# A change to a kernel

A Trainium2 kernel in raw Bass. Each change is traced through the code before it is run; then its result is given, and at the end why.

## The inputs

The reference program's inputs, by name, type and shape:

~~~text
L0_attn_x: float32 [1, 2048, 512]
L0_attn_Win: float32 [64, 512]
L0_attn_bin: float32 [64]
L0_attn_ln1_w: float32 [4, 64]
L0_attn_ln1_b: float32 [4, 64]
L0_attn_phz_re: float32 [4, 64]
L0_attn_phz_im: float32 [4, 64]
L0_attn_lc_re: float32 [4, 64]
L0_attn_lc_im: float32 [4, 64]
L0_attn_sc_lin: float32 [4, 64]
L0_attn_ln2_w: float32 [4, 64]
L0_attn_ln2_b: float32 [4, 64]
L0_attn_W1: float32 [4, 256, 64]
L0_attn_b1: float32 [4, 256]
L0_attn_W2: float32 [4, 64, 256]
L0_attn_b2: float32 [4, 64]
L0_attn_lnl_w: float32 [64]
L0_attn_lnl_b: float32 [64]
L0_attn_Wout: float32 [512, 64]
L0_attn_bout: float32 [512]
L0_ffn_codebook: float32 [8192, 8]
L0_ffn_idx_gate: int32 [1376, 64]
L0_ffn_idx_up: int32 [1376, 64]
L0_ffn_idx_down: int32 [512, 172]
~~~

## The kernel

This version passes the check below. Parts that the changes do not touch are left out, as marked.

~~~python
from contextlib import ExitStack
import numpy as np
import concourse.bass as bass
from concourse import mybir
F32 = mybir.dt.float32
F32R = mybir.dt.float32r
I32 = mybir.dt.int32
U16 = mybir.dt.uint16
ALU = mybir.AluOpType
ACT = mybir.ActivationFunctionType
P = 128
EPS = 1e-5
TINY = 1e-30
LN1_W, LN1_B, SC_LIN, LN2_W, LN2_B, B2, PHZ_RE, PHZ_IM, LC_RE, LC_IM, B1 = range(11)
PER_LAYER = 12
COS_C, SIN_C, DECAY, STATE0, B1P = 12, 13, 14, 15, 16
LAYER_COLS = 18
def build(nc, a, out):
    L, D = a["L0_attn_ln1_w"].shape
    T, V = a["L0_attn_x"].shape[1:]
    FF = a["L0_attn_W1"].shape[1]
    CB, CS = a["L0_ffn_codebook"].shape
    INNER = a["L0_ffn_idx_gate"].shape[0]
    C = 512
    NC = T // C
    NT = T // P
    TPC = C // P
    KT = V // P
    FK = FF // P
    FULL = INNER // P
    REST = INNER - FULL * P
    JG = V // CS
    JD = P // CS
    JH = JG // 2
    JP = JG + JH
    GROUPS = JP // JD
    QUADS = JP // 4
    TILES = FULL + 1
    PICKED = TILES - 1
    LOW = 512
    LT = LOW // P
    HIGH = CB // LOW
    SHARES = (6, 4)
    TURN_DOWN = (8, 6)
    FIRST_DOWN = 8
    EXTRA = 16
    JE = JP - EXTRA
    AHEAD = 4
    NL = L * PER_LAYER
    LNL_W, LNL_B, BIN, ROWS = NL, NL + 1, NL + 2, NL + 3
# ... lines 51 to 54 left out
    parts = nc.dram_tensor("index_parts", (PICKED + 1, 2, JP, P), U16).ap()
    with ctx:
        def sb(name, shape, dt=F32, where=ctx):
            return where.enter_context(nc.sbuf_tensor(name, shape, dt))
        def sem(name):
            return ctx.enter_context(nc.semaphore(name))
        bank = [ctx.enter_context(nc.psum_tensor(f"bank{i}", [P, 512], F32)) for i in range(8)]
# ... lines 62 to 65 left out
        stage_down = [sb(f"stage_down{b}", [P, KT, P]) for b in range(2)]
        idx_gate = [sb(f"idx_gate{b}", [P, JH], I32) for b in range(2)]
        idx_down = [sb(f"idx_down{b}", [P, KT, JD], I32) for b in range(2)]
        stage_more = sb("stage_more", [P, JE * CS])
        idx_more = sb("idx_more", [P, JE], I32)
        stats = sb("stats", [P, NT, 6])
        mv = sb("mv", [P, NT, 2])
# ... lines 73 to 75 left out
        eps = sb("eps", [P, 1])
        book = [sb(f"book{p}", [P, LT, CS * HIGH], F32R) for p in range(2)]
        adder = sb("adder", [P, 2 * P - CS], F32R)
        low_of = sb("low_of", [P, LT])
        high_of = sb("high_of", [P, 1])
        with attn_ctx:
            def at(name, shape, dt=F32):
                return sb(name, shape, dt, attn_ctx)
# ... lines 84 to 90 left out
            woutt = at("woutt", [D + 1, V])
            book_in = at("book_in", [P, HIGH, LT, CS])
            adder_in = at("adder_in", [P, 2 * P - CS])
            iota_low = at("iota_low", [P, LT], I32)
            iota_m = at("iota_m", [P, 1], I32)
# ... lines 96 to 103 left out
            sinp = at("sinp", [P, L, 10])
            small = at("small", [P, 12, L])
            sgn = at("sgn", [P, 1])
            perm = at("perm", [P, P])
            dup_ident = at("dup_ident", [P, D])
            centre = at("centre", [D, P])
            mean_p = at("mean_p", [P, P])
            mean_d = at("mean_d", [D, P])
            turn = at("turn", [P, P])
            turn_a = at("turn_a", [P, P])
            scale_add = at("scale_add", [P, D])
            w1_in = at("w1_in", [P, L * FK, D])
            w2_in = at("w2_in", [D, L, FF])
            win_in = at("win_in", [D, V])
            wout_in = at("wout_in", [P, KT, D])
            w1t_all = at("w1t_all", [D, L, FF])
            w2t_all = at("w2t_all", [P, L, FK, D])
            w1t = at("w1t", [D, FF])
            w2t = at("w2t", [P, FK, D])
            wint = at("wint", [P, KT, D])
            bout_row = at("bout_row", [1, V])
        xt, tabq, tmp = ff, g, xn
        high_f, low_f = (b[:, :, :].rearrange("p c n -> p (c n)")[:, 0:(PICKED + 1) * JP] for b in (sq, rs))
        high_i, low_i = (b[:, :, :].bitcast(I32).rearrange("p c n -> p (c n)")[:, 0:(PICKED + 1) * JP] for b in (sq, rs))
        picked_idx = high_i.rearrange("p (k j) -> p k j", k=PICKED + 1)
        x1t_lo = sb("x1t_lo", [P, KT, T], F32R)
        wg = [sb(f"wg{b}", [P, 2, KT, P], F32R) for b in range(2)]
        wu = [sb(f"wu{b}", [P, 2, KT, P], F32R) for b in range(2)]
        wd = [sb(f"wd{b}", [P, 2, V], F32R) for b in range(2)]
        prod = sb("prod", [P, 2, C])
        act_hi = sb("act_hi", [P, 2, T], F32R)
        act_lo = sb("act_lo", [P, 2, T], F32R)
        one_hot = [sb(f"one_hot{b}", [P, LT, 4 * P], F32R) for b in range(2)]
        chosen = [sb(f"chosen{b}", [P, 2, 4 * P], F32R) for b in range(2)]
        bc = [sb(f"bc{b}", [P, 2, 4 * P], U16) for b in range(4)]
        sem_names = """gate_index_in0 gate_index_in1 down_index_in0 down_index_in1 gate_in0 gate_in1 down_in0 down_in1
            x_in0 x_in1 x_in2 x_in3 rows_in w_in bout_in consts_made masks_made turned_w turned_x x_kept h_made bout_made
            cols_made phase_sqrt phase_tanh q_made mag_made link b1_sum b1_made layer_cols w_copied
            centred squared averaged rooted normed silu_made rotated scanned damped mixed h_mid normed2
            spread ff_made ff_back last_normed attn_out x_added aggregated rstd_made shift_made warmed x1_made x1_turned x1_hi x1_lo
            turned_stage w_hi w_lo gate_made up_made gate_silu product act_hi_made act_lo_made
            down_made down_added out_normed stored h_sum book_in idx_in idx_cleared idx_split parts_turned
            parts_kept parts_out bc_in0 bc_in1 bc_in2 bc_in3 one_hot_made candidates chosen_made more_in idx_more_in more_turned more_hi more_lo summed picked_kept iotas_made book_made w_kept eps_made means_made bout_sum
            stage_claimed spread_claimed rows_claimed lay_kept turn_begun turned_back stats_made""".split()
        s = {n: sem(n) for n in sem_names}
        ROW_DMAS = 10 + FK + 3
        def quads_before(n, slot):
            return slot if n is None else n * QUADS + slot + EXTRA // 4
        block = ctx.enter_context(nc.Block())
        @block.sync
        def _(sp):
            ig, iu = a["L0_ffn_idx_gate"], a["L0_ffn_idx_up"]
            idn = a["L0_ffn_idx_down"].rearrange("(q p) j -> p q j", p=P)
            last = FULL * P
            def gate_index(b, k, waited):
                if waited is not None:
                    sp.wait_ge(s[f"gate_in{b}"], waited * (16 * JH))
                    sp.sem_inc(s["rows_claimed"], 1)
                sp.dma_start(idx_gate[b][:, :], ig[bass.ds(k * P, P), JH:JG]).then_inc(s[f"gate_index_in{b}"], 16)
            def down_index(b, k, waited):
                if waited is not None:
                    sp.wait_ge(s[f"down_in{b}"], waited * (16 * KT * JD))
                    sp.sem_inc(s["rows_claimed"], 1)
                sp.dma_start(idx_down[b][:, :, :], idn[:, :, bass.ds(k * JD, JD)]).then_inc(s[f"down_index_in{b}"], 16)
            def spread_parts(n, slots):
                for slot in slots:
                    sp.wait_ge(s["chosen_made"], quads_before(n, slot) - 3)
                    sp.sem_inc(s["spread_claimed"], 1)
                    src = parts[bass.ds(n, 1), :, 4 * slot:4 * slot + 4, :].rearrange("o m j p -> o m (j p)").to_broadcast([P, 2, 4 * P])
                    sp.dma_start(bc[slot % 4][:, :, :], src).then_inc(s[f"bc_in{slot % 4}"], 16)
            sp.dma_start(idx_more[:, 0:JG], iu[0:P, :]).then_inc(s["idx_more_in"], 16)
            sp.dma_start(idx_more[:, JG:JE], ig[0:P, 0:JH - EXTRA]).then_inc(s["idx_more_in"], 16)
            per_layer = ["L0_attn_ln1_w", "L0_attn_ln1_b", "L0_attn_sc_lin", "L0_attn_ln2_w", "L0_attn_ln2_b", "L0_attn_b2",
                         "L0_attn_phz_re", "L0_attn_phz_im", "L0_attn_lc_re", "L0_attn_lc_im"]
            for n, name in enumerate(per_layer):
                sp.dma_start(rows[n:NL:PER_LAYER, :].rearrange("l (o d) -> l o d", o=2),
                             a[name].rearrange("l (o d) -> l o d", o=1).to_broadcast([L, 2, D])).then_inc(s["rows_in"], 16)
            for k in range(FK):
                sp.dma_start(rows[B1 + k:NL:PER_LAYER, :], a["L0_attn_b1"][:, k * P:(k + 1) * P]).then_inc(s["rows_in"], 16)
            for n, name in ((LNL_W, "L0_attn_lnl_w"), (LNL_B, "L0_attn_lnl_b"), (BIN, "L0_attn_bin")):
                sp.dma_start(rows[n:n + 1, :].rearrange("r (o d) -> r o d", o=2),
                             a[name].rearrange("(r o d) -> r o d", r=1, o=1).to_broadcast([1, 2, D])).then_inc(s["rows_in"], 16)
            sp.dma_start(picked_idx[:, 0:PICKED - 1, 0:JG], iu[P:last, :].rearrange("(k p) j -> p k j", p=P)).then_inc(s["idx_in"], 16)
            sp.dma_start(picked_idx[:, 0:PICKED - 1, JG:JP], ig[P:last, 0:JH].rearrange("(k p) j -> p k j", p=P)).then_inc(s["idx_in"], 16)
            for b in range(2):
                gate_index(b, b, None)
                down_index(b, b, None)
            sp.wait_ge(s["idx_cleared"], 2)
            sp.dma_start(picked_idx[:, PICKED, 0:EXTRA], ig[0:P, JH - EXTRA:JH]).then_inc(s["idx_in"], 16)
            sp.dma_start(picked_idx[0:REST, PICKED - 1, 0:JG], iu[last:INNER, :]).then_inc(s["idx_in"], 16)
            sp.dma_start(picked_idx[0:REST, PICKED - 1, JG:JP], ig[last:INNER, 0:JH]).then_inc(s["idx_in"], 16)
            for half in range(2):
                sp.dma_start(book_in[:, 8 * half:8 * half + 8, :, :],
                             a["L0_ffn_codebook"][half * CB // 2:(half + 1) * CB // 2, :].rearrange("(h k p) e -> p h k e", k=LT, p=P)
                             ).then_inc(s["book_in"], 16)
            for k in range(PICKED + 1):
                sp.wait_ge(s["parts_kept"], k + 1)
                sp.dma_start(parts[k].rearrange("m j p -> j m p"), parts_t[:, k, :, :]).then_inc(s["parts_out"], 16)
            sp.wait_ge(s["parts_out"], 16 * (PICKED + 1))
            sp.wait_ge(s["last_normed"], NC)
            for slot in range(EXTRA // 4):
                src = parts[PICKED:PICKED + 1, :, 4 * slot:4 * slot + 4, :].rearrange("o m j p -> o m (j p)").to_broadcast([P, 2, 4 * P])
                sp.dma_start(bc[slot % 4][:, :, :], src).then_inc(s[f"bc_in{slot % 4}"], 16)
            with sp.Fori(0, FULL // 2 - 1) as i:
                for b in range(2):
                    turned = TURN_DOWN[b] + 5
# ... lines 210 to 212 left out
                    down_index(b, 2 * i + 2 + b, i + 1)
                    spread_parts(2 * i + b, range(turned, QUADS))
            spread_parts(PICKED - 2, range(4))
            sp.wait_ge(s["gate_in0"], (FULL // 2) * (16 * JH))
            sp.dma_start(idx_gate[0][0:REST, :], ig[last:INNER, JH:JG]).then_inc(s["gate_index_in0"], 16)
            spread_parts(PICKED - 2, range(4, TURN_DOWN[0] + 5))
            sp.wait_ge(s["down_in0"], (FULL // 2) * (16 * KT * JD))
            sp.dma_start(idx_down[0][:, :, 0:REST // CS], idn[:, :, FULL * JD:]).then_inc(s["down_index_in0"], 16)
            spread_parts(PICKED - 2, range(TURN_DOWN[0] + 5, QUADS))
            spread_parts(PICKED - 1, range(QUADS))
            for t in range(NT):
                sp.wait_ge(s["out_normed"], t + 1)
                sp.dma_start(y_out[:, t, :], x[:, t, :]).then_inc(s["stored"], 16)
            sp.wait_ge(s["stored"], 16 * NT)
        @block.gpsimd
        def _(pool):
            pool.memset(ident[:, :], 0.0).then_inc(s["consts_made"], 1)
            pool.memset(perm[:, :], 0.0).then_inc(s["consts_made"], 1)
            pool.memset(dup_ident[:, :], 0.0).then_inc(s["consts_made"], 1)
            pool.wait_ge(s["consts_made"], 3)
            pool.affine_select(out=ident[:, :], in_=ident[:, :], compare_op=ALU.not_equal, fill=1.0, base=0,
                               pattern=[[-1, P]], channel_multiplier=1).then_inc(s["masks_made"], 1)
            for base, m in ((-D, perm), (D, perm), (0, dup_ident), (-D, dup_ident)):
                if base == D or (base == -D and m is dup_ident):
                    pool.wait_ge(s["masks_made"], 2 if m is perm else 4)
                pool.affine_select(out=m[:, :], in_=m[:, :], compare_op=ALU.not_equal, fill=1.0, base=base,
                                   pattern=[[-1, m.shape[1]]], channel_multiplier=1).then_inc(s["masks_made"], 1)
            pool.memset(adder_in[:, :], 0.0).then_inc(s["consts_made"], 1)
            pool.wait_ge(s["consts_made"], 4)
            block8 = adder_in[:, P - CS:P]
            pool.memset(block8, 1.0).then_inc(s["consts_made"], 1)
            pool.iota(iota_low[:, :], pattern=[[P, LT]], base=0, channel_multiplier=1).then_inc(s["iotas_made"], 1)
            pool.iota(iota_m[:, :], pattern=[[0, 1]], base=0, channel_multiplier=1).then_inc(s["iotas_made"], 1)
            pool.wait_ge(s["consts_made"], 5)
            pool.affine_select(out=block8, in_=block8, compare_op=ALU.is_ge, fill=0.0, base=0,
                               pattern=[[-HIGH, CS]], channel_multiplier=1).then_inc(s["masks_made"], 1)
            pool.wait_ge(s["masks_made"], 6)
            pool.affine_select(out=block8, in_=block8, compare_op=ALU.is_ge, fill=0.0, base=HIGH - 1,
                               pattern=[[HIGH, CS]], channel_multiplier=-1).then_inc(s["masks_made"], 1)
            def gather(dst, idx, sm):
                pool.indirect_dma_start(dst, None, a["L0_ffn_codebook"],
                                        bass.IndirectOffsetOnAxis(ap=idx, axis=0)).then_inc(sm, 16)
            def gather_gate(b, n):
                for j in range(JH):
                    gather(stage_gate[b][0:n, j * CS:(j + 1) * CS], idx_gate[b][0:n, j:j + 1], s[f"gate_in{b}"])
            def gather_down(b, jd):
                for q in range(KT):
                    for j in range(jd):
                        gather(stage_down[b][:, q, j * CS:(j + 1) * CS], idx_down[b][:, q, j:j + 1], s[f"down_in{b}"])
            def may_gather(index_in, arrived, turned):
                pool.wait_ge(s[index_in], arrived)
                pool.wait_ge(s["turned_stage"], turned)
                pool.sem_inc(s["stage_claimed"], 1)
            pool.wait_ge(s["idx_more_in"], 32)
            for j in range(JE):
                gather(stage_more[:, j * CS:(j + 1) * CS], idx_more[:, j:j + 1], s["more_in"])
            with pool.Fori(0, FULL // 2) as i:
                for b in range(2):
                    k = 2 * i + b
                    k = 2 * i + b
                    may_gather(f"gate_index_in{b}", i * 16 + 16, 2 * k - 3 + AHEAD)
                    gather_gate(b, P)
                    may_gather(f"down_index_in{b}", i * 16 + 16, 2 * k - 2 + AHEAD)
                    gather_down(b, JD)
            may_gather("gate_index_in0", (FULL // 2) * 16 + 16, 2 * FULL - 3 + AHEAD)
            gather_gate(0, REST)
            may_gather("down_index_in0", (FULL // 2) * 16 + 16, 2 * FULL - 2 + AHEAD)
            gather_down(0, REST // CS)
        @block.scalar
        def _(act):
            def load_x(c):
                act.dma_start(x[:, c * TPC:(c + 1) * TPC, :], x_in[:, c * TPC:(c + 1) * TPC, :]).then_inc(s[f"x_in{c}"], 16)
            load_x(0)
            act.dma_start(win_in[:, :], a["L0_attn_Win"]).then_inc(s["w_in"], 16)
            act.dma_start(w1_in[:, :, :], a["L0_attn_W1"].rearrange("l (k p) d -> p (l k) d", p=P)).then_inc(s["w_in"], 16)
            act.dma_start(w2_in[:, :, :], a["L0_attn_W2"].rearrange("l d f -> d l f")).then_inc(s["w_in"], 16)
            act.dma_start(wout_in[:, :, :], a["L0_attn_Wout"].rearrange("(k p) d -> p k d", p=P)).then_inc(s["w_in"], 16)
            act.dma_start(bout_row[:, :], a["L0_attn_bout"].rearrange("(o v) -> o v", o=1)).then_inc(s["bout_in"], 16)
            for c in range(1, NC):
                load_x(c)
            def keep_x(t):
                act.wait_ge(s["turned_x"], t + 1)
                c = t // TPC
                if c >= 2:
                    act.wait_ge(s["h_sum"], c - 1)
                act.activation(xt[:, c % 2 * 2:c % 2 * 2 + 2, :, (t % TPC) * P:(t % TPC + 1) * P],
                               bank[4 + t % 4][:, :].rearrange("p (a b n) -> p a b n", a=2, b=2), ACT.Copy).then_inc(s["x_kept"], 1)
            def keep_h(c):
                act.wait_ge(s["h_sum"], c + 1)
                act.activation(h[:, c * C:(c + 1) * C], bank[c][0:D, :], ACT.Identity, bias=last_cols[0:D, 2:3]).then_inc(s["h_made"], 1)
            for t in range(TPC):
                keep_x(t)
            act.wait_ge(s["q_made"], 1)
            act.activation(small[:, 8, :], small[:, 7, :], ACT.Sqrt).then_inc(s["phase_sqrt"], 1)
            for t in range(TPC, 2 * TPC):
                keep_x(t)
            act.wait_ge(s["mag_made"], 1)
            act.activation(cols[:, :, DECAY], small[:, 9, :], ACT.Tanh).then_inc(s["phase_tanh"], 1)
            act.wait_ge(s["cols_made"], 1)
            keep_h(0)
            for c in range(2, NC):
                for t in range(c * TPC, (c + 1) * TPC):
                    keep_x(t)
                keep_h(c - 1)
            keep_h(NC - 1)
            for k in range(PICKED + 1):
                act.wait_ge(s["parts_turned"], k + 1)
                act.activation(parts_t[:, k, :, :], bank[4 + k % 4][0:JP, 0:2 * P].rearrange("j (m p) -> j m p", m=2),
                               ACT.Copy).then_inc(s["parts_kept"], 1)
            def root(dst, src):
                return act.activation(dst, src, ACT.Abs_reciprocal_sqrt, bias=eps[0:dst.shape[0], :])
            act.sem_inc(s["warmed"], AHEAD)
            act.wait_ge(s["eps_made"], 1)
            with act.Fori(0, L) as l:
                act.wait_ge(s["warmed"], l + AHEAD)
# ... lines 328 to 339 left out
                act.wait_ge(s["h_made"], l * NC + NC)
                act.wait_ge(s["w_kept"], 5)
                act.activation(w1t[:, :], w1t_all[:, bass.ds(l, 1), :].rearrange("d o f -> d (o f)"), ACT.Copy).then_inc(s["w_copied"], 1)
                act.activation(w2t[:, :, :].rearrange("p k d -> p (k d)"),
# ... lines 344 to 361 left out
            def keep_x1(t):
                act.wait_ge(s["x1_turned"], t + 1)
                act.activation(x1t_hi[:, :, t * P:(t + 1) * P], bank[4 + t % 4][:, :].rearrange("p (k n) -> p k n", k=KT),
                               ACT.Copy).then_inc(s["x1_hi"], 1)
            def normalize(t, shifted, signal):
                act.wait_ge(s["shift_made"], shifted)
                act.activation(x[:, t, :], x[:, t, :], ACT.Identity, bias=shift[:, t:t + 1], scale=rstd[:, t:t + 1]).then_inc(s[signal], 1)
# ... lines 369 to 376 left out
            def keep_picked(b, n, g):
                act.wait_ge(s["summed"], quads_before(n, 4 * g + 4))
                w, q = (wu[b], g) if g < KT else (wg[b], g - KT)
                act.activation(w[:, :, q, :], bank[3][:, 0:2 * P].rearrange("p (m n) -> p m n", m=2), ACT.Copy).then_inc(s["picked_kept"], 1)
            def gate_hi(b, k, n):
                act.wait_ge(s["turned_stage"], 2 * k + 1 + AHEAD)
                act.activation(wg[b][:, 0, 2:KT, 0:n], bank[0][:, 0:2 * P].rearrange("p (k n) -> p k n", k=2)[:, :, 0:n],
                               ACT.Copy).then_inc(s["w_hi"], 1)
            def down_hi(b, k, n):
                act.wait_ge(s["turned_stage"], 2 * k + 2 + AHEAD)
                act.activation(wd[b][0:n, 0, :], bank[2][0:n, :], ACT.Copy).then_inc(s["w_hi"], 1)
            def silu(b, k, n, c):
                act.wait_ge(s["gate_made"], NC * k + c + 1)
                act.wait_ge(s["act_lo_made"], NC * k + c - 1 + AHEAD)
                act.activation(prod[0:n, c % 2, :], bank[0][0:n, :], ACT.Silu).then_inc(s["gate_silu"], 1)
            def product_hi(b, k, n, c):
                act.wait_ge(s["product"], NC * k + c + 1 + AHEAD)
                act.activation(act_hi[0:n, b, c * C:(c + 1) * C], prod[0:n, c % 2, :], ACT.Copy).then_inc(s["act_hi_made"], 1)
            act.sem_inc(s["picked_kept"], AHEAD - 1)
            act.sem_inc(s["gate_silu"], AHEAD)
            act.wait_ge(s["more_turned"], 1)
            act.activation(wu[0][:, 0, :, :], bank[1][:, :].rearrange("p (k n) -> p k n", k=KT), ACT.Copy).then_inc(s["more_hi"], 1)
            act.wait_ge(s["more_turned"], 2)
            act.activation(wg[0][:, 0, 0, :], bank[2][:, 0:P], ACT.Copy).then_inc(s["more_hi"], 1)
            act.wait_ge(s["summed"], EXTRA // 4)
            act.activation(wg[0][:, :, 1, :], bank[3][:, 0:2 * P].rearrange("p (m n) -> p m n", m=2), ACT.Copy).then_inc(s["picked_kept"], 1)
            with act.Fori(0, FULL // 2) as i:
                for b in range(2):
                    k = 2 * i + b
                    gate_hi(b, k, P)
                    for slot in range(QUADS):
                        if slot % 4 == 0 and slot:
                            keep_picked(1 - b, k, slot // 4 - 1)
                        c, share = divmod(slot, SHARES[b])
                        if c < NC and share == SHARES[b] // 2:
                            silu(b, k, P, c)
                        if 1 <= c <= NC and share == 1:
                            product_hi(b, k, P, c - 1)
                        if slot == TURN_DOWN[b]:
# ... lines 416 to 419 left out
            def out_roots(c):
                act.wait_ge(s["aggregated"], NT + (c + 1) * TPC)
                tiles = slice(c * TPC, (c + 1) * TPC)
                root(rstd[:, tiles], mv[:, tiles, 1:2].rearrange("p t o -> p (t o)")).then_inc(s["rstd_made"], 1)
            gate_hi(0, FULL, REST)
            for c in range(NC):
                silu(0, FULL, REST, c)
                product_hi(0, FULL, REST, c)
                if c == 0:
                    down_hi(0, FULL, REST)
                if c == NC - 2:
                    out_roots(0)
# ... lines 432 to 437 left out
        def _(pe):
            def mm(dst, lhs, rhs, start=True, stop=True):
                return pe.matmul(dst, lhs, rhs, start=start, stop=stop)
            pe.sem_inc(s["turned_stage"], AHEAD)
            pe.wait_ge(s["masks_made"], 1)
            pe.wait_ge(s["rows_in"], 16 * ROW_DMAS)
            pe.transpose(bank[0][:, 0:ROWS], rows[:, :], ident[0:ROWS, 0:ROWS]).then_inc(s["turned_w"], 1)
            def turn_x(t):
                if t % TPC == 0:
                    pe.wait_ge(s[f"x_in{t // TPC}"], 16)
                if t >= 4:
                    pe.wait_ge(s["x_kept"], t - 3)
                for k in range(KT):
                    last = pe.transpose(bank[4 + t % 4][:, k * P:(k + 1) * P], x[:, t, k * P:(k + 1) * P], ident[:, :])
                last.then_inc(s["turned_x"], 1)
            def h_in(c):
                pe.wait_ge(s["x_kept"], (c + 1) * TPC)
                if c == 0:
                    pe.wait_ge(s["w_kept"], 5)
                    pe.wait_ge(s["b1_made"], 1)
                for k in range(KT):
                    last = mm(bank[c][0:D, :], wint[:, k, :], xt[:, c % 2 * 2 + k // 2, k % 2, :], k == 0, k == KT - 1)
                last.then_inc(s["h_sum"], 1)
# ... lines 461 to 470 left out
            last.then_inc(s["turned_w"], 1)
            pe.wait_ge(s["w_kept"], 2)
            for k in range(KT):
                last = pe.transpose(bank[1][:, k * D:(k + 1) * D], win_in[:, k * P:(k + 1) * P], ident[0:D, 0:D])
# ... lines 475 to 480 left out
            pe.wait_ge(s["cols_made"], 1)
            pe.wait_ge(s["w_kept"], 5)
            for m in range(L * FK):
                last = mm(bank[0][:, m:m + 1], w1t_all[:, m // FK, (m % FK) * P:(m % FK + 1) * P], cols[0:D, m // FK, LN2_B:LN2_B + 1])
            last.then_inc(s["b1_sum"], 1)
            mm(bank[3][0:1, :], last_cols[0:D, 1:2], woutt[0:D, :]).then_inc(s["bout_sum"], 1)
            h_in(0)
            for c in range(2, NC):
# ... lines 489 to 494 left out
            for k in range(PICKED + 1):
                if k < 4:
                    pe.wait_ge(s["x_kept"], NT)
                else:
                    pe.wait_ge(s["parts_kept"], k - 3)
                for m, part in enumerate((low_f, high_f)):
                    last = pe.transpose(bank[4 + k % 4][0:JP, m * P:(m + 1) * P], part[:, k * JP:(k + 1) * JP], ident[:, :])
                last.then_inc(s["parts_turned"], 1)
            pe.wait_ge(s["parts_kept"], PICKED + 1)
            pe.wait_ge(s["means_made"], 3)
            pe.wait_ge(s["h_made"], NC)
            with pe.Fori(0, L) as l:
# ... lines 507 to 542 left out
            def turn_x1(t):
                pe.wait_ge(s["x1_made"], t + 1)
                if t >= 4:
                    pe.wait_ge(s["x1_lo"], t - 3)
                for k in range(KT):
                    last = pe.transpose(bank[4 + t % 4][:, k * P:(k + 1) * P], x[:, t, k * P:(k + 1) * P], ident[:, :])
                last.then_inc(s["x1_turned"], 1)
# ... lines 550 to 557 left out
            def exact3(dst, w, v, start, stop):
                mm(dst, w[0], v[0], start, False)
                mm(dst, w[0], v[1], False, False)
                return mm(dst, w[1], v[0], False, stop)
            def candidates(n, slot):
                done = quads_before(n, slot)
                pe.wait_ge(s["one_hot_made"], done + 1)
                if n is not None or slot >= 2:
                    pe.wait_ge(s["chosen_made"], done - 1)
                for m in range(2):
                    for q in range(LT):
                        last = mm(bank[4 + 2 * (slot % 2) + m][:, :], book[m][:, q, :], one_hot[slot % 2][:, q, :], q == 0, q == LT - 1)
                last.then_inc(s["candidates"], 1)
            def add_up(n, slot):
                pe.wait_ge(s["chosen_made"], quads_before(n, slot) + 1)
                if n is not None and slot % 4 == 0:
                    pe.wait_ge(s["picked_kept"], n * GROUPS + slot // 4 + AHEAD)
                for jj in range(4):
                    j = slot % 4 * 4 + jj
                    last = mm(bank[3][:, 0:2 * P].rearrange("p (m n) -> p m n", m=2), adder[:, P - CS - CS * j:2 * P - CS - CS * j],
                              chosen[slot % 2][:, :, jj * P:(jj + 1) * P], j == 0, j == JD - 1)
                last.then_inc(s["summed"], 1)
            def turn_gate(b, i, k, n):
                pe.wait_ge(s["gate_silu"], NC * k + AHEAD)
                pe.wait_ge(s[f"gate_in{b}"], i * (16 * JH) + 16 * JH)
                for q in range(2):
                    last = pe.transpose(bank[0][:, q * P:q * P + n], stage_gate[b][0:n, q * P:(q + 1) * P], ident[0:n, 0:n])
                last.then_inc(s["turned_stage"], 1)
            def turn_down(b, i, n):
                if b == 0:
                    pe.wait_ge(s["down_added"], NT * i + AHEAD)
                pe.wait_ge(s[f"down_in{b}"], i * (16 * KT * JD) + 16 * KT * (n // CS))
                for q in range(KT):
                    last = pe.transpose(bank[2][0:n, q * P:(q + 1) * P], stage_down[b][:, q, 0:n], ident[:, :])
                last.then_inc(s["turned_stage"], 1)
            def hidden(b, k, n, c, share, shares):
                tok = slice(c * C, (c + 1) * C)
                count = 2 * KT * 3
                for m in range(share * count // shares, (share + 1) * count // shares):
                    is_up, (q, part) = m // (KT * 3), divmod(m % (KT * 3), 3)
                    first, last = m % (KT * 3) == 0, m % (KT * 3) == KT * 3 - 1
                    w, dst, made, read = (wu[b], 1, "up_made", "product") if is_up else (wg[b], 0, "gate_made", "gate_silu")
                    if m == 0 and c == 0:
                        pe.wait_ge(s["picked_kept"], k * GROUPS + AHEAD)
                        pe.wait_ge(s["w_hi"], 2 * k + 1)
                        pe.wait_ge(s["w_lo"], 2 * k + 1)
                    if first:
                        pe.wait_ge(s[read], NC * k + c + AHEAD)
                    done = mm(bank[dst][0:n, :], w[:, part // 2, q, 0:n], (x1t_hi, x1t_lo, x1t_hi)[part][:, q, tok], first, last)
                    if last:
                        done.then_inc(s[made], 1)
            def down(i, k, n, tiles, t, banks):
                if t == 0:
                    pe.wait_ge(s["w_hi"], 2 * k + 2)
                    pe.wait_ge(s["w_lo"], 2 * k + 2)
                if t % TPC == 0:
                    pe.wait_ge(s["act_hi_made"], NC * k + t // TPC + 1)
                    pe.wait_ge(s["act_lo_made"], NC * k + t // TPC + 1 + AHEAD)
                if t >= len(banks):
                    pe.wait_ge(s["down_added"], NT * i + t + 1 - len(banks) + AHEAD)
                tok = slice(t * P, (t + 1) * P)
                for b in range(tiles):
                    last = exact3(bank[banks[t % len(banks)]][:, :], (act_hi[0:n, b, tok], act_lo[0:n, b, tok]),
                                  (wd[b][0:n, 0, :], wd[b][0:n, 1, :]), b == 0, b == tiles - 1)
                last.then_inc(s["down_made"], 1)
            pe.wait_ge(s["x_added"], NT)
            pe.wait_ge(s["more_in"], 16 * JE)
            for dst, first, count in ((1, 0, KT), (2, KT, 1)):
                for q in range(count):
                    last = pe.transpose(bank[dst][:, q * P:(q + 1) * P], stage_more[:, (first + q) * P:(first + q + 1) * P], ident[:, :])
                last.then_inc(s["more_turned"], 1)
            for slot in range(EXTRA // 4 + 1):
                if slot < 2:
                    pe.wait_ge(s["x1_lo"], NT - 2 + 2 * slot)
                if slot < EXTRA // 4:
                    candidates(None, slot)
                if slot:
                    add_up(None, slot - 1)
            pe.wait_ge(s["more_hi"], 2)
            pe.wait_ge(s["more_lo"], 2)
            with pe.Fori(0, FULL // 2) as i:
                for b in range(2):
                    k = 2 * i + b
                    for slot in range(QUADS + 1):
                        if slot < QUADS:
                            candidates(k, slot)
                        if slot == 0:
                            turn_gate(b, i, k, P)
                        if 0 < slot < QUADS:
                            add_up(k, slot - 1)
                        if 1 <= slot <= NC * SHARES[b]:
                            c, share = divmod(slot - 1, SHARES[b])
                            hidden(b, k, P, c, share, SHARES[b])
                        if slot == TURN_DOWN[b]:
                            turn_down(b, i, P)
                        if b and 0 <= slot - FIRST_DOWN < NT:
                            down(i, k, P, 2, slot - FIRST_DOWN, (2,))
                        if slot == QUADS:
                            add_up(k, slot - 1)
            turn_gate(0, FULL // 2, FULL, REST)
            for c in range(NC + 1):
                if c < NC:
                    hidden(0, FULL, REST, c, 0, 1)
                if c == 0:
                    turn_down(0, FULL // 2, REST)
                else:
                    for t in range((c - 1) * TPC, c * TPC):
                        down(FULL // 2, FULL, REST, 1, t, (2, 4, 5, 6))
        @block.vector
        def _(v):
            chained = [0]
            def link(ins):
                chained[0] += 1
                ins.then_inc(s["link"], 1)
                v.wait_ge(s["link"], chained[0])
            def tt(o, x0, x1, op):
                return v.tensor_tensor(o, x0, x1, op)
            v.sem_inc(s["act_lo_made"], AHEAD)
            v.sem_inc(s["product"], AHEAD)
            v.sem_inc(s["down_added"], AHEAD)
            v.memset(picked_idx[REST:P, PICKED - 1, :], 0).then_inc(s["idx_cleared"], 1)
            v.memset(picked_idx[:, PICKED, EXTRA:JP], 0).then_inc(s["idx_cleared"], 1)
            v.memset(eps[:, :], EPS).then_inc(s["eps_made"], 1)
            v.memset(mean_p[:, :], 1.0 / P).then_inc(s["means_made"], 1)
            v.memset(mean_d[:, :], 1.0 / D).then_inc(s["means_made"], 1)
            v.memset(hn[D:D + 1, :], 1.0)
            v.memset(sgn[0:D, :], 1.0)
# ... lines 685 to 690 left out
            v.tensor_scalar(centre[:, 0:D], ident[0:D, 0:D], -1.0 / D, None, ALU.add)
            v.tensor_scalar(centre[:, D:P], ident[0:D, 0:D], -1.0 / D, None, ALU.add).then_inc(s["means_made"], 1)
            v.wait_ge(s["turned_w"], 1)
            v.tensor_copy(cols[:, :, 0:PER_LAYER], bank[0][:, 0:NL].rearrange("p (l k) -> p l k", l=L))
# ... lines 695 to 697 left out
            S = [small[:, n, :] for n in range(12)]
# ... lines 699 to 718 left out
            v.wait_ge(s["turned_w"], 2)
            v.tensor_copy(w1t_all[:, 0:2, :].rearrange("d l f -> d (l f)"), bank[1][0:D, :]).then_inc(s["w_kept"], 1)
            v.wait_ge(s["turned_w"], 3)
            v.tensor_copy(w1t_all[:, 2:4, :].rearrange("d l f -> d (l f)"), bank[2][0:D, :]).then_inc(s["w_kept"], 1)
            v.wait_ge(s["turned_w"], 4)
            v.tensor_copy(w2t_all[:, :, :, :].rearrange("p l k d -> p (l k d)"), bank[3][:, :]).then_inc(s["w_kept"], 1)
            v.wait_ge(s["turned_w"], 5)
            v.tensor_copy(wint[:, :, :].rearrange("p k d -> p (k d)"), bank[1][:, 0:KT * D]).then_inc(s["w_kept"], 1)
            v.wait_ge(s["turned_w"], 6)
            v.tensor_copy(woutt[0:D, :], bank[2][0:D, :]).then_inc(s["w_kept"], 1)
            v.wait_ge(s["phase_sqrt"], 1)
            tt(S[9], S[2], S[8], ALU.mult).then_inc(s["mag_made"], 1)
            link(v.reciprocal(S[3], S[8]))
            def unit(k, x0, y0):
                tt(S[0], x0, x0, ALU.mult)
                link(tt(S[1], y0, y0, ALU.mult))
                link(tt(S[4], S[0], S[1], ALU.add))
                link(v.tensor_scalar(S[0], S[4], -0.5, 1.5, ALU.mult, ALU.add))
                tt(cosp[:, :, k], x0, S[0], ALU.mult)
                link(tt(sinp[:, :, k], y0, S[0], ALU.mult))
# ... lines 739 to 742 left out
            v.tensor_tensor(cols[:, :, B1P:B1P + FK], cols[:, :, B1:B1 + FK], bank[0][:, 0:L * FK].rearrange("p (l k) -> p l k", l=L),
                            ALU.add).then_inc(s["b1_made"], 1)
            v.wait_ge(s["bout_sum"], 1)
            v.wait_ge(s["bout_in"], 16)
            tt(woutt[D:D + 1, :], bank[3][0:1, :], bout_row[:, :], ALU.add).then_inc(s["bout_made"], 1)
# ... lines 748 to 774 left out
            with v.Fori(0, L) as l:
                v.wait_ge(s["h_made"], l * NC + NC)
                v.tensor_copy(tab_l[:, :], tab[:, bass.ds(l, 1), :].rearrange("p o c -> p (o c)"))
                v.tensor_copy(lay[:, :], cols[:, bass.ds(l, 1), :].rearrange("p o c -> p (o c)")).then_inc(s["lay_kept"], 1)
                v.wait_ge(s["lay_kept"], l + 1)
                v.tensor_scalar(turn_a[:, :], perm[:, :], lay[:, SIN_C:SIN_C + 1], None, ALU.mult).then_inc(s["turn_begun"], 1)
                v.tensor_scalar(scale_add[:, :], dup_ident[:, :], lay[:, SC_LIN:SC_LIN + 1], None, ALU.mult)
                v.wait_ge(s["turn_begun"], l + 1)
                v.scalar_tensor_tensor(turn[:, :], ident[:, :], lay[:, COS_C:COS_C + 1], turn_a[:, :], ALU.mult, ALU.add
                                       ).then_inc(s["layer_cols"], 1)
# ... lines 785 to 787 left out
                for c in range(NC):
                    v.wait_ge(s["silu_made"], l * NC + c + 1)
                    tt(xn[:, c, :], sq[:, c, :], tab_l[:, :], ALU.mult).then_inc(s["turned_back"], 1)
                    v.wait_ge(s["turned_back"], l * NC + c + 1)
                    if c:
                        v.wait_ge(s["rotated"], l * (NC - 1) + c)
                    state = bank[4 + c - 1][:, 0:1] if c else lay[:, STATE0:STATE0 + 1]
                    v.tensor_tensor_scan(g[:, c, :], lay[:, DECAY:DECAY + 1].to_broadcast([P, C]), xn[:, c, :], state,
                                         ALU.mult, ALU.add).then_inc(s["scanned"], 1)
# ... lines 797 to 806 left out
                for c in range(NC):
                    v.wait_ge(s["ff_back"], l * NC + c + 1)
                    hc = h[:, c * C:(c + 1) * C]
                    v.scalar_tensor_tensor(hc, bank[c][0:D, :], lay[0:D, B2:B2 + 1], hc, ALU.add, ALU.add).then_inc(s["h_made"], 1)
            v.wait_ge(s["iotas_made"], 2)
            v.wait_ge(s["masks_made"], 7)
            v.wait_ge(s["book_in"], 32)
# ... lines 814 to 817 left out
            for q in range(LT):
                link(v.tensor_copy(book[0][:, q, :].rearrange("p (e h) -> p h e", e=CS), book_in[:, :, q, :]))
                tt(book[1][:, q, :].rearrange("p (e h) -> p h e", e=CS), book_in[:, :, q, :],
                   book[0][:, q, :].rearrange("p (e h) -> p h e", e=CS).bitcast(F32), ALU.subtract).then_inc(s["book_made"], 1)
            for c in range(NC):
                v.wait_ge(s["rooted"], L * 2 * NC + c + 1)
                v.scalar_tensor_tensor(hn[0:D, c * C:(c + 1) * C], bank[c][0:D, :], last_cols[0:D, 0:1], rs[0:D, c, :],
                                       ALU.mult, ALU.mult).then_inc(s["last_normed"], 1)
            def measure(t, n):
                v.bn_stats(stats[:, t, :], x[:, t, :]).then_inc(s["stats_made"], 1)
                v.wait_ge(s["stats_made"], n + 1)
                v.bn_aggr(mv[:, t, :], stats[:, t, :]).then_inc(s["aggregated"], 1)
            def make_shift(first, n, roots):
                v.wait_ge(s["rstd_made"], roots)
                tiles = slice(first, first + n)
                v.scalar_tensor_tensor(shift[:, tiles], mv[:, tiles, 0:1].rearrange("p t o -> p (t o)"), -1.0, rstd[:, tiles],
                                       ALU.mult, ALU.mult).then_inc(s["shift_made"], 1)
            def keep_lo(t):
                v.wait_ge(s["x1_hi"], t + 1)
                tt(x1t_lo[:, :, t * P:(t + 1) * P], bank[4 + t % 4][:, :].rearrange("p (k n) -> p k n", k=KT),
                   x1t_hi[:, :, t * P:(t + 1) * P].bitcast(F32), ALU.subtract).then_inc(s["x1_lo"], 1)
            def one_hots(n, slot):
                v.wait_ge(s[f"bc_in{slot % 4}"], 16 if n is None else n * (16 * QUADS // 4) + 16 * (slot // 4) + 32)
                if n is not None or slot >= 2:
                    v.wait_ge(s["candidates"], quads_before(n, slot) - 1)
                for q in range(LT):
                    last = v.tensor_scalar(one_hot[slot % 2][:, q, :], bc[slot % 4][:, 0, :], low_of[:, q:q + 1], None,
                                           ALU.is_equal)
                last.then_inc(s["one_hot_made"], 1)
            for t in range(NT + 4):
                if t == NT + 1:
# ... lines 849 to 859 left out
            def choose(n, slot):
                v.wait_ge(s["candidates"], quads_before(n, slot) + 1)
                if n is not None or slot >= 2:
                    v.wait_ge(s["summed"], quads_before(n, slot) - 1)
                for m in range(2):
                    last = v.scalar_tensor_tensor(chosen[slot % 2][:, m, :], bc[slot % 4][:, 1, :], high_of[:, 0:1],
                                                  bank[4 + 2 * (slot % 2) + m][:, :], ALU.is_equal, ALU.mult)
                last.then_inc(s["chosen_made"], 1)
            def gate_lo(b, k, n):
                v.wait_ge(s["w_hi"], 2 * k + 1)
                tt(wg[b][:, 1, 2:KT, 0:n], bank[0][:, 0:2 * P].rearrange("p (k n) -> p k n", k=2)[:, :, 0:n],
                   wg[b][:, 0, 2:KT, 0:n].bitcast(F32), ALU.subtract).then_inc(s["w_lo"], 1)
            def down_lo(b, k, n):
                v.wait_ge(s["w_hi"], 2 * k + 2)
                tt(wd[b][0:n, 1, :], bank[2][0:n, :], wd[b][0:n, 0, :].bitcast(F32), ALU.subtract).then_inc(s["w_lo"], 1)
            def product(b, k, n, c):
                v.wait_ge(s["up_made"], NC * k + c + 1)
                v.wait_ge(s["gate_silu"], NC * k + c + 1 + AHEAD)
                pc = prod[0:n, c % 2, :]
                tt(pc, pc, bank[1][0:n, :], ALU.mult).then_inc(s["product"], 1)
            def product_lo(b, k, n, c):
                v.wait_ge(s["act_hi_made"], NC * k + c + 1)
                tok = slice(c * C, (c + 1) * C)
                tt(act_lo[0:n, b, tok], prod[0:n, c % 2, :], act_hi[0:n, b, tok].bitcast(F32), ALU.subtract).then_inc(s["act_lo_made"], 1)
            def add_down(i, t, banks):
                v.wait_ge(s["down_made"], NT * i + t + 1)
                tt(x[:, t, :], x[:, t, :], bank[banks[t % len(banks)]][:, :], ALU.add).then_inc(s["down_added"], 1)
            choose(None, 0)
            one_hots(None, 2)
            v.wait_ge(s["more_hi"], 1)
            tt(wu[0][:, 1, :, :], bank[1][:, :].rearrange("p (k n) -> p k n", k=KT), wu[0][:, 0, :, :].bitcast(F32), ALU.subtract
               ).then_inc(s["more_lo"], 1)
            choose(None, 1)
            one_hots(None, 3)
            v.wait_ge(s["more_hi"], 2)
            tt(wg[0][:, 1, 0, :], bank[2][:, 0:P], wg[0][:, 0, 0, :].bitcast(F32), ALU.subtract).then_inc(s["more_lo"], 1)
            choose(None, 2)
            choose(None, 3)
# ... lines 898 to 927 left out
            for c in range(NC + 1):
# ... lines 929 to 933 left out
                else:
                    for t in range((c - 1) * TPC, c * TPC):
                        add_down(FULL // 2, t, (2, 4, 5, 6))
                        v.wait_ge(s["down_added"], NT * (FULL // 2) + t + 1 + AHEAD)
                        measure(t, NT + t)
                if c >= 2:
                    make_shift((c - 2) * TPC, TPC, NT + c - 1)
            make_shift((NC - 1) * TPC, TPC, NT + NC)
_INS = ["L0_attn_x", "L0_attn_Win", "L0_attn_bin", "L0_attn_ln1_w", "L0_attn_ln1_b", "L0_attn_phz_re", "L0_attn_phz_im",
# ... lines 943 to 945 left out
def kernel(**inputs):
# ... lines 947 to 950 left out
    for name in _INS:
        array = np.ascontiguousarray(inputs[name])
        arrays[f"in_{name}"] = array
        args[name] = nc.dram_tensor(f"in_{name}", array.shape, mybir.dt.from_np(array.dtype), kind="ExternalInput").ap()
    shape = inputs["L0_attn_x"].shape
    out = nc.dram_tensor("out_x", shape, F32, kind="ExternalOutput").ap()
# ... lines 957 to 960 left out
~~~

## The check

Each version is built for the chip and then run in the instruction-level simulator with its race detector on. The run must end, and the outputs must be finite and agree with the reference within bounds. A version can fail by a data race, a semaphore race, a deadlock, NaN or inf, wrong values, a read of memory that it has not written, or a refusal by the build. The simulator fills memory that was never written with NaN and refuses most reads of bytes that still belong to an earlier tile.

## Change 1, to the kernel above

~~~diff
--- before.py
+++ after.py
@@ -252,12 +252,21 @@
             def gather(dst, idx, sm):
                 pool.indirect_dma_start(dst, None, a["L0_ffn_codebook"],
                                         bass.IndirectOffsetOnAxis(ap=idx, axis=0)).then_inc(sm, 16)
-            def gather_gate(b, n):
+            def landed(sm, base, m, ahead, step):
+                if m >= ahead and m % step == 0:
+                    pool.wait_ge(s[sm], base + 16 * (m - ahead + 1) if ahead else base + 16 * m)
+            def gather_gate(b, n, base):
+                ahead, step = ((0, 8), (2, 1))[b]
                 for j in range(JH):
+                    if j:
+                        landed(f"gate_in{b}", base, j, ahead, step)
                     gather(stage_gate[b][0:n, j * CS:(j + 1) * CS], idx_gate[b][0:n, j:j + 1], s[f"gate_in{b}"])
-            def gather_down(b, jd):
+            def gather_down(b, jd, base):
+                ahead, step = ((4, 1), (0, 4))[b]
                 for q in range(KT):
                     for j in range(jd):
+                        if q or j:
+                            landed(f"down_in{b}", base, q * jd + j, ahead, step)
                         gather(stage_down[b][:, q, j * CS:(j + 1) * CS], idx_down[b][:, q, j:j + 1], s[f"down_in{b}"])
             def may_gather(index_in, arrived, turned):
                 pool.wait_ge(s[index_in], arrived)
@@ -265,19 +274,21 @@
                 pool.sem_inc(s["stage_claimed"], 1)
             pool.wait_ge(s["idx_more_in"], 32)
             for j in range(JE):
+                if j:
+                    landed("more_in", 0, j, 3, 1)
                 gather(stage_more[:, j * CS:(j + 1) * CS], idx_more[:, j:j + 1], s["more_in"])
             with pool.Fori(0, FULL // 2) as i:
                 for b in range(2):
                     k = 2 * i + b
                     k = 2 * i + b
                     may_gather(f"gate_index_in{b}", i * 16 + 16, 2 * k - 3 + AHEAD)
-                    gather_gate(b, P)
+                    gather_gate(b, P, i * (16 * JH))
                     may_gather(f"down_index_in{b}", i * 16 + 16, 2 * k - 2 + AHEAD)
-                    gather_down(b, JD)
+                    gather_down(b, JD, i * (16 * KT * JD))
             may_gather("gate_index_in0", (FULL // 2) * 16 + 16, 2 * FULL - 3 + AHEAD)
-            gather_gate(0, REST)
+            gather_gate(0, REST, (FULL // 2) * (16 * JH))
             may_gather("down_index_in0", (FULL // 2) * 16 + 16, 2 * FULL - 2 + AHEAD)
-            gather_down(0, REST // CS)
+            gather_down(0, REST // CS, (FULL // 2) * (16 * KT * JD))
         @block.scalar
         def _(act):
             def load_x(c):
~~~

### Trace

1. The hunks in order.
   - Hunk 1a adds `landed(sm, base, m, ahead, step)`, a `pool.wait_ge` on a gather semaphore.
   - Hunk 1b gives `gather_gate` a `base` and waits on `gate_in{b}` with (ahead, step) = (0, 8) for b=0 and (2, 1) for b=1. The buffers are still `stage_gate` and `idx_gate`.
   - Hunk 1c gives `gather_down` a `base` and waits on `down_in{b}` with (4, 1) for b=0 and (0, 4) for b=1. The buffers are `stage_down` and `idx_down`.
   - Hunk 2a adds waits on `more_in` with (3, 1) to the `stage_more` loop.
   - Hunk 2b passes the bases `i * (16 * JH)` and `i * (16 * KT * JD)`, and the `FULL // 2` forms for the tail.
   - No tile, PSUM bank, destination or increment changes.

2. Sizes. `bank` is 512 wide and `wd` is copied from a whole bank, so V=512 and KT=4. `book_in[:, 8 * half:8 * half + 8]` covers HIGH=16 in two halves, so CB=8192. The block of the adder takes HIGH rows for each of CS columns over 128 rows, so CS=8. Hence JG=64, JD=16, JH=32, JP=96 and JE=80. A gate fill is 32 gathers (512 counts), a down fill 64 gathers (1024 counts), and the extra stage 80 gathers (1280 counts).

3. `landed` as Python. The conditional covers the whole second argument: `base + 16 * (m - ahead + 1)` when ahead is nonzero, otherwise `base + 16 * m`. With a loop base it is a register expression plus a constant, the form already used in `i * 16 + 16`. `step` is never zero. The call is well formed.

4. Can the waits hang? At call m, exactly m gathers of the fill have been issued. The target with ahead=0 is 16·m, which those m can supply. With ahead=2 the target at m=31 is 16·30=480, under 16·31. With ahead=4 at m=63 it is 16·60=960, under 1008. With ahead=3 at m=79 it is 16·77=1232, under 1264. Pool waits only for its own already issued transfers, whose index tiles have arrived by `may_gather` or `pool.wait_ge(s["idx_more_in"], 32)`. No cycle arises.

5. Are the bases right? For gate b at trip i, each earlier trip added 16·32=512, so the base is 512·i. For down, each adds 1024. The tail uses FULL // 2 fills of buffer 0, which matches `(FULL // 2) * (16 * JH)`. The partial tail down fill issues 4·(REST // CS) gathers and numbers them with `q * jd + j`, jd being `REST // CS`, so m stays equal to the gathers issued. Bases agree.

6. Is the previous fill of a buffer finished when a new one starts? For gate k, `may_gather` waits `turned_stage` ≥ 2k-3+AHEAD. The gate turn of k-2 raises it to AHEAD+2(k-2)+1 = AHEAD+2k-3, after PE waited `i * (16 * JH) + 16 * JH` on the full count. So at base, every earlier increment has landed and only gathers of the present fill can move the semaphore. For down the same arithmetic gives 2k-2+AHEAD. Stale counts are excluded, so any ambiguity lies within one fill.

7. The waits with ahead=0. Gate 0: m=8 waits base+128 with exactly 8 gathers issued, m=16 waits base+256, m=24 waits base+384. Each is the total issued so far, so all increments are required and no choice among them exists. Down 1 at m=4, 8, …, 60 likewise waits 16·m. These waits close on `base + 16 * m` being everything in flight.

8. The waits with ahead>0, starting with the first executed, `more_in`. The trips: j=0, 1, 2 issue three gathers with no wait between (j=1 and j=2 fail `m >= ahead`). At j=3 the line evaluates `pool.wait_ge(s["more_in"], 0 + 16 * (3 - 3 + 1))`, that is ≥16, with 48 counts possible. Which increments can supply the 16?

9. Each `gather` does `.then_inc(sm, 16)` on the one semaphore. The Trainium skill's DMA page says that a DMA runs on up to 16 engines that finish independently, that on the GpSimd path each of the 16 posts its own +1, and that two DMAs in flight on one semaphore let the later one's early completions fill the count of the earlier one. So value 16 may be ten engines of gather 0 and six of gather 1, or all of gather 1. The wait is met by different sets of increments.

10. Could issue order on the one Pool queue save it? The same page says that DMAs through one engine are not ordered at completion and that nothing orders them across the 16 engines. A strongly ordered semaphore write orders writes within one engine only. Gather 0 may lag on one engine while gathers 1 and 2 have passed there is excluded, yet another engine can be ahead, so the sum of 16 does not identify gather 0. The order is not established.

11. Does anything read data on the strength of the partial wait? No: PE still waits `pe.wait_ge(s["more_in"], 16 * JE)`, and `turn_gate` and `turn_down` wait full counts. So values stay right, and destinations are disjoint columns `j * CS:(j + 1) * CS`. The consequence is not a data race or wrong numbers. It remains a wait that different increments can meet, which the check lists as a failure in itself.

12. A middle and last trip confirm it: j=40 waits 16·38=608 with 640 issued; j=79 waits 1232 with 1264 issued. At j=4 the target is 32 with 64 issued. From the second wait on, two or more gathers can always be outstanding.

13. Gate 1, (2, 1): m=2 waits base+16 with 32 issued, again one of two in flight. Down 0, (4, 1): m=4 waits base+16 with 64 issued, one of four. Both repeat the fault in the loop, later than `more_in`.

14. How does the printed code otherwise treat in-flight transfers? Loads of x use four semaphores `x_in0` to `x_in3`, and `bc_in{slot % 4}` has one transfer in flight each, since `spread_parts` waits `chosen_made`. `rows_in`, `book_in`, `stored` and `parts_out` are waited at full totals. The waits on `w_in` and `idx_in` stand in lines left out, so nothing is drawn from them. No printed wait asks for part of what several DMAs in flight are adding.

15. Weighing. Build legality, bases, termination and final data all close. The partial waits with ahead 3, 2 and 4 do not close; the first is `more_in` ≥ 16 at j=3, present on every schedule as soon as three gathers are in flight. The forecast is a report of a semaphore race at that wait; the doubt left is whether the detector treats gathers of one Pool queue as completing in order.

Verdict before the run: it fails with a semaphore race (chance of passing: 22 in 100).

### Result

The version failed with a semaphore race.

~~~text
SemaphoreRace: Pool (I-827) waits for semaphore $186 more_in >= 16, which can be met by Pool (I-818) (incremented it to 16) and also by Pool (I-824) (incremented it to 48): on hardware the wait may pass after either.
~~~

## Trying a fix

Steps 8 and 9 found it: I-818 and I-824 are the first and third `stage_more` gathers, at counts 16 and 48, and I-827 is the j=3 wait for 16. Step 13's waits share it. Each wait must count every gather issued, in batches no larger than before.

~~~diff
--- before.py
+++ after.py
@@ -257,5 +257,5 @@
                     pool.wait_ge(s[sm], base + 16 * (m - ahead + 1) if ahead else base + 16 * m)
             def gather_gate(b, n, base):
-                ahead, step = ((0, 8), (2, 1))[b]
+                ahead, step = ((0, 8), (0, 2))[b]
                 for j in range(JH):
                     if j:
@@ -263,5 +263,5 @@
                     gather(stage_gate[b][0:n, j * CS:(j + 1) * CS], idx_gate[b][0:n, j:j + 1], s[f"gate_in{b}"])
             def gather_down(b, jd, base):
-                ahead, step = ((4, 1), (0, 4))[b]
+                ahead, step = 0, 4
                 for q in range(KT):
                     for j in range(jd):
@@ -276,5 +276,5 @@
             for j in range(JE):
                 if j:
-                    landed("more_in", 0, j, 3, 1)
+                    landed("more_in", 0, j, 0, 3)
                 gather(stage_more[:, j * CS:(j + 1) * CS], idx_more[:, j:j + 1], s["more_in"])
             with pool.Fori(0, FULL // 2) as i:
~~~

With `ahead` 0 each wait asks for `base + 16 * m`, all that the issued gathers can add, and later gathers are ordered after it. At most 3, 2 and 4 gathers stay in flight, as before. The turn waits keep fills apart, so the bases hold. No wait asks for more than was issued. The remaining risk is a register-valued wait inside the loop that the `more_in` report hid. Chance of passing: 90 in 100.

The patched version passed the check.

The run confirms that waiting for every issued gather removes the reported race, and the loop's waits raised nothing further; the patched version was not run on a chip. It cures the fault and keeps the 3, 2 and 4 limits, but gives up the sliding overlap: each batch drains before the next starts. One semaphore per gather in flight, with PE's and SP's waits split to match, would keep it. The gate 1 and down 0 edits were not tested alone.

## Why change 1 failed

The rule follows from what the Trainium skill's DMA page says of two DMAs in flight on one semaphore: a semaphore shared by DMAs in flight identifies a finished DMA only when the wait asks for all that they can add. Before the change no printed Pool wait used a gather semaphore, and PE asked for full totals.

On a chip the early pass only loosens pacing. No data depends on it: columns are disjoint, and PE still waits `16 * JE` and full gate and down counts. Wrong results there do not follow from the code (not run).

The trace in hindsight. The trace's forecast was right by the right cause; steps 8 and 9 decided it. Recounted: 608 of 640, 1232 of 1264, 480 of 496 and 960 of 1008 hold. Step 9 is false in "or all of gather 1": by the DMA page an increment lands only after every earlier write from its engine, and all 16 engines post, so all of gather 1 implies gather 0's 16 too, value 32. The ten-and-six mix stands. Step 13's further faults (gate 1, down 0) were not reported by the failing run; the patched version has neither. Step 15's doubt is settled for this wait: the detector does not take the increments of `more_in` by gathers of one Pool queue as landing in order. Step 14 set `w_in` and `idx_in` aside as left out.

To carry over. When a change paces DMAs by waiting on their shared semaphore, compare each wait's target with all counts issued by then; a smaller target is safe only where the increments that it leaves out are ordered after those that it counts. Otherwise raise it to that total, or give each DMA in flight its own semaphore.
